# A change to a kernel

A Trainium2 kernel in raw Bass. Each change is traced through the code before it is run; then its result is given, and at the end why.

## The inputs

From the reference program:

~~~python
kernel_name = 'mk_macaron_d2_jaxref_r8_e85d33'
~~~

The reference program's inputs, by name, type and shape:

~~~text
L0_attn_x: float32 [8, 512, 256]
L0_attn_w_qkv: float32 [256, 768]
L0_attn_w_out: float32 [256, 256]
L0_attn_decay_param: float32 [16]
L0_ffn_weight: float32 [256, 256]
L0_ffn_scale: float32 [256]
L0_ffn_expert_masks: float32 [32, 256, 256]
L0_ffn_router_w: float32 [32, 256]
L1_attn_wq: float32 [256, 256]
L1_attn_bq: float32 [256]
L1_attn_wk: float32 [256, 256]
L1_attn_bk: float32 [256]
L1_attn_wv: float32 [256, 256]
L1_attn_bv: float32 [256]
L1_attn_wo: float32 [256, 256]
L1_attn_bo: float32 [256]
L1_ffn_Wa: float32 [256, 768]
L1_ffn_Wp: float32 [256, 256]
L1_ffn_w_std: float32 [16]
L1_ffn_w_rec: float32 [16]
~~~

## The kernel

This version passes the check below. Parts that the changes do not touch are left out, as marked.

~~~python
from contextlib import ExitStack
import concourse.bass as bass
from concourse import mybir
F32 = mybir.dt.float32
BF16 = mybir.dt.bfloat16
I32 = mybir.dt.int32
ALU = mybir.AluOpType
ACT = mybir.ActivationFunctionType
AX_X = mybir.AxisListType.X
P = 128
NBATCH, T, C = 8, 512, 256
TPB = T // P
NT = NBATCH * TPB
KC = C // P
H, HD = 16, 16
E = 32
NSLOT = 64
EPS = 1e-5
G = 4
NG = H // G
SLOT = 32
MASKED = -1.0e30
ROWS = 98
PARTS_Q = (0, 1, 2, 0, 1, 0)
PARTS_K = (0, 0, 0, 1, 1, 2)
def macaron_kernel(nc, x_in, dec_wqkv, dec_wout, dec_param, ffn_w, ffn_scale, ffn_masks, ffn_router,
# ... lines 27 to 29 left out
    with ctx:
        def sb(name, shape, dt=F32):
            return ctx.enter_context(nc.sbuf_tensor(name, shape, dt))
        pb = ctx.enter_context(nc.psum_tensor("pb", [P, 8, 512], F32))
        xn_dram = nc.dram_tensor("xn_dram", [NT * P, C], F32).ap()
        slots_dram = nc.dram_tensor("slots_dram", [NSLOT * P, C], F32).ap()
        x_sb = sb("x_sb", [P, NT, C])
        xn = sb("xn", [P, TPB, C])
        xnT = sb("xnT", [P, KC, T])
# ... lines 39 to 43 left out
        ident = sb("ident", [P, P])
        ident_bf = sb("ident_bf", [P, P], BF16)
        mask_ts = sb("mask_ts", [P, P], BF16)
        mask_st = sb("mask_st", [P, P], BF16)
        arena = sb("arena", [P, E * KC * C])
        w_exp = arena[:, :].rearrange("p (e n) -> p e n", e=E)
        qst = arena[:, 0:4096].bitcast(BF16)
        kst = arena[:, 4096:8192].bitcast(BF16)
        qst_h = qst.rearrange("p (h t) -> p h t", h=H)
        kst_h = kst.rearrange("p (h t) -> p h t", h=H)
        probs = arena[:, 8192:16384].rearrange("p (r g n) -> p r g n", r=2, g=G)
# ... lines 55 to 62 left out
        bias_qk = sb("bias_qk", [P, 2, KC])
        bias_v = sb("bias_v", [P, C])
        bias_o = sb("bias_o", [P, C])
# ... lines 66 to 74 left out
        class Semaphores:
            def __init__(self, name):
                self.name, self.held = name, []
            def __call__(self, n):
                self.held.append(nc.alloc_semaphore(f"{self.name}_{n}"))
# ... lines 80 to 85 left out
        def norm_stats(dve, i, mv_ready, rstd_ready):
            for t in range(TPB):
                dve.bn_stats(stats[:, t, :], x_sb[:, bass.ds(i * TPB + t, 1), :])
            dve.drain()
            for t in range(TPB):
                dve.bn_aggr(mv[:, t, :], stats[:, t, :])
            dve.drain()
            dve.tensor_scalar(var_eps[:, :], mv[:, :, 1], EPS, None, ALU.add).then_inc(mv_ready, 1)
            dve.wait_ge(rstd_ready, i + 1)
        def norm_rstd(pool, i, mv_ready, rstd_ready):
            pool.wait_ge(mv_ready, i + 1)
            pool.tensor_tensor(rstd[:, :], var_eps[:, :], powers[:, 0:TPB], ALU.pow).then_inc(rstd_ready, 1)
        def norm_apply(dve, i, xn_ready):
            for t in range(TPB):
                dve.tensor_scalar(xn[:, t, :], x_sb[:, bass.ds(i * TPB + t, 1), :].rearrange("p a c -> p (a c)"),
                                  mv[:, t, 0:1], rstd[:, t:t + 1],
                                  ALU.subtract, ALU.mult).then_inc(xn_ready, 1)
        def transpose_tokens(pe, i, xn_ready, xnT_psum):
            for t in range(TPB):
                pe.wait_ge(xn_ready, i * TPB + (t + 1))
                for k in range(KC):
                    last = pe.transpose(pb[:, k, t * P:(t + 1) * P], xn[:, t, k * P:(k + 1) * P], ident[:, :])
            last.then_inc(xnT_psum, 1)
# ... lines 109 to 212 left out
                xn_ready, xn_free, xn_stored = sem("xn_ready"), sem("xn_free"), sem("xn_stored")
                xnT_psum, xnT_ready, logits_psum, logits_copied = (sem("xnT_psum"), sem("xnT_ready"),
                                                                   sem("logits_psum"), sem("logits_copied"))
                mv_ready, rstd_ready, xn_kept = sem("mv_ready"), sem("rstd_ready"), sem("xn_kept")
# ... lines 217 to 260 left out
        def ffn_experts(name):
            with Semaphores(name) as sem, ExitStack() as bc:
# ... lines 263 to 300 left out
                gatT = bc.enter_context(nc.sbuf_tensor(f"{name}_gatT", [P, 2, KC, P], F32))
# ... lines 302 to 517 left out
        def decay_attention(name):
            with Semaphores(name) as sem, ExitStack() as bc:
# ... lines 520 to 530 left out
                mv_ready, rstd_ready, xn_ready, xn_free = (sem("mv_ready"), sem("rstd_ready"), sem("xn_ready"),
                                                           sem("xn_free"))
                xnT_psum, xnT_ready, q_psum, k_psum, v_psum = (sem("xnT_psum"), sem("xnT_ready"), sem("q_psum"),
                                                               sem("k_psum"), sem("v_psum"))
                q_read, k_read, v_read, phi_ready = sem("q_read"), sem("k_read"), sem("v_read"), sem("phi_ready")
                dots_ready, den_psum, mixed_ready, o_psum, x_added, run_ready, qkv_ready = (
# ... lines 537 to 540 left out
                def _(sp):
                    sp.dma_start(rate, dec_param).then_inc(param_loaded, 16)
                @block.gpsimd
                def _(pool):
# ... lines 545 to 558 left out
                def _(act):
# ... lines 560 to 562 left out
                    with act.Fori(0, NBATCH) as i:
                        act.wait_ge(xnT_psum, i + 1)
                        act.activation(xnT[:, :, :].rearrange("p k t -> p (k t)"),
                                       pb[:, 0:2, :].rearrange("p k t -> p (k t)"), ACT.Copy).then_inc(xnT_ready, 1)
                        act.sem_inc(xn_free, 1)
                        act.wait_ge(mixed_ready, i + 1)
                        for bank, got, rel, ex, read in ((2, q_psum, relu_q, exp_q, q_read),
                                                         (4, k_psum, relu_k, exp_k, k_read)):
                            src = pb[:, bank:bank + 2, :].rearrange("p k t -> p (k t)")
                            act.wait_ge(got, i + 1)
                            act.activation(rel, src, ACT.Relu)
                            act.activation(ex, src, ACT.Exp).then_inc(read, 1)
                @block.tensor
                def _(pe):
                    pe.sem_inc(xn_free, 1)
                    pe.sem_inc(x_added, 1)
                    pe.sem_inc(v_read, 1)
                    pe.wait_ge(consts, 1)
                    with pe.Fori(0, NBATCH) as i:
                        pe.wait_ge(x_added, i + 1)
                        transpose_tokens(pe, i, xn_ready, xnT_psum)
                        pe.wait_ge(xnT_ready, i + 1)
                        pe.wait_ge(v_read, i + 1)
                        for bank, col, done in ((2, 0, q_psum), (4, C, k_psum), (6, 2 * C, v_psum)):
                            for c in range(KC):
                                for k in range(KC):
                                    last = pe.matmul(pb[:, bank + c, :], wdec[:, k, col + c * P:col + (c + 1) * P],
                                                     xnT[:, k, :], start=(k == 0), stop=(k == KC - 1))
                            last.then_inc(done, 1)
                        pe.wait_ge(q_read, i + 1)
                        pe.wait_ge(dots_ready, i + 1)
                        for c in range(KC):
                            last = pe.matmul(pb[:, 2 + c, :], block_ones, kt(run_k)[:, c, :], start=True, stop=True)
                        last.then_inc(den_psum, 1)
                        pe.wait_ge(mixed_ready, i + 2)
                        for t in range(TPB):
                            for c in range(KC):
                                last = pe.matmul(pb[:, t // 2, (t % 2) * C:(t % 2 + 1) * C],
                                                 kt(mixed)[:, c, t * P:(t + 1) * P], wdec_out[:, c, :],
                                                 start=(c == 0), stop=(c == KC - 1))
                        last.then_inc(o_psum, 1)
                @block.vector
                def _(dve):
# ... lines 606 to 611 left out
                    for c in range(KC):
                        dve.tensor_scalar(kt(decay)[:, c, :], kt(decay)[:, c, :], rate[:, c:c + 1], None, ALU.mult)
# ... lines 614 to 616 left out
                    with dve.Fori(0, NBATCH) as i:
                        norm_stats(dve, i, mv_ready, rstd_ready)
                        dve.wait_ge(xn_free, i + 1)
                        norm_apply(dve, i, xn_ready)
                        dve.wait_ge(q_read, i + 1)
                        dve.scalar_tensor_tensor(relu_q, exp_q, 1.0, relu_q, ALU.min, ALU.add)
                        dve.wait_ge(k_read, i + 1)
                        dve.scalar_tensor_tensor(relu_k, exp_k, 1.0, relu_k, ALU.min, ALU.add)
                        dve.drain()
                        dve.wait_ge(v_psum, i + 1)
                        dve.tensor_tensor(kv, pb[:, 6:8, :].rearrange("p k t -> p (k t)"), relu_k,
                                          ALU.mult).then_inc(v_read, 1)
                        dve.tensor_tensor_scan(run_k, decay, relu_k, 0.0, ALU.mult, ALU.add)
                        dve.drain()
                        dve.tensor_tensor(run_k, run_k, relu_q, ALU.mult).then_inc(dots_ready, 1)
                        dve.tensor_tensor_scan(run_kv, decay, kv, 0.0, ALU.mult, ALU.add)
                        dve.drain().then_inc(run_ready, 1)
                        dve.wait_ge(den_psum, i + 1)
                        dve.wait_ge(qkv_ready, i + 1)
                        dve.tensor_scalar(kv, pb[:, 2:4, :].rearrange("p k t -> p (k t)"), 1e-6, None, ALU.max)
                        dve.drain()
                        dve.reciprocal(kv, kv)
                        dve.drain()
                        dve.tensor_tensor(mixed, relu_q, kv, ALU.mult).then_inc(mixed_ready, 1)
                        dve.wait_ge(o_psum, i + 1)
                        xi = x_sb[:, bass.ds(i * TPB, TPB), :].rearrange("p t c -> p (t c)")
                        dve.tensor_tensor(xi, pb[:, 0:2, :].rearrange("p k t -> p (k t)"), xi,
                                          ALU.add).then_inc(x_added, 1)
                        dve.drain()
        def score_columns(causal, half):
            if not causal:
                return [(s * 256, half * 256, 256) for s in range(TPB)]
# ... lines 649 to 659 stand in the diff
                o_t = carve(NG * T).rearrange("p (g t) -> p g t", g=NG)
                turned = carve(T)
                den = carve(T // SLOT)
# ... lines 663 to 914 stand in the diff
            return v
        def store_out():
            with ExitStack() as bc:
                stored = bc.enter_context(nc.semaphore("stored"))
                block = bc.enter_context(nc.Block())
                @block.sync
                def _(sp):
                    for b in range(NBATCH):
                        sp.dma_start(out[b * T:(b + 1) * T, :].rearrange("(t p) c -> p t c", p=P),
                                     x_sb[:, b * TPB:(b + 1) * TPB, :]).then_inc(stored, 16)
                    sp.wait_ge(stored, 16 * NBATCH)
        with Semaphores("prep") as sem, ExitStack() as bc:
            prepare(sem, bc)
        for n, layer in enumerate(layers):
            if layer == "ffn":
                ffn_route(f"r{n}")
                ffn_experts(f"e{n}")
            elif layer == "decay":
                decay_attention(f"d{n}")
            elif layer == "causal":
                attention(f"a{n}", True)
            elif layer == "full":
                attention(f"a{n}", False)
        store_out()
LAYERS = ("ffn", "decay", "ffn", "causal", "full", "causal")
def _laid_out(inp):
    import numpy as np
    H, HD, KC, P, E, C = 16, 16, 2, 128, 32, 256
    a = {k: np.asarray(v) for k, v in inp.items()}
    def chunked(w):
        return w.reshape(KC, P, -1).transpose(1, 0, 2)
    def head_minor(w):
        return w.reshape(C, 2, 8, HD).transpose(0, 1, 3, 2).reshape(C, C)
# ... lines 948 to 984 left out
def kernel(**inputs):
# ... lines 986 to 991 left out
    for name, a in _laid_out(inputs).items():
        arrays[f"in_{name}"] = a
        args.append(nc.dram_tensor(f"in_{name}", a.shape, _mybir.dt.from_np(a.dtype), kind="ExternalInput").ap())
# ... lines 995 to 998 left out
~~~

## The check

Each version is built for the chip and then run in the instruction-level simulator with its race detector on. The run must end, and the outputs must be finite and agree with the reference within bounds. A version can fail by a data race, a semaphore race, a deadlock, NaN or inf, wrong values, a read of memory that it has not written, or a refusal by the build. The simulator fills memory that was never written with NaN and refuses most reads of bytes that still belong to an earlier tile.

## Change 1, to the kernel above

~~~diff
--- before.py
+++ after.py
@@ -649,11 +649,83 @@
             if half == 0:
                 return [(0, 0, 256), (256, 128, 128)]
             return [(0, 256, 256), (256, 256, 256), (512, 256, 256), (768, 384, 128)]
+        def attention_plan(causal):
+            pv_cost, row_cost = (0.3, 0.2) if causal else (0.5, 0.22)
+            def items(rows, offset):
+                out = []
+                for r in rows:
+                    out.append(("row", offset, r))
+                    if r % 16 == 1 and r > 16:
+                        out.append(("turn_max", offset, r // 16 - 1))
+                    if r == NROWS - 1:
+                        out.append(("turn_max", offset, NG - 1))
+                return out
+            prologue = [("norm", 0)] + [("turn_x", 0, k) for k in range(KC)]
+            for n in range(NQK):
+                prologue.append(("project", 0, n))
+                if n:
+                    prologue.append(("second", 0, n - 1))
+            prologue += [("second", 0, NQK - 1), ("value", 0, 0), ("value", 0, 1)] + items(range(EARLY), 0)
+            def body(last):
+                base = []
+                def pv(slot):
+                    n, s = divmod(slot - 5, 4)
+                    if slot >= 5 and s < len(score_columns(causal, n % 2)):
+                        base.append(("pv", n, s))
+                        if n % 2 and s == 3:
+                            base.append(("divide", n // 2))
+                for u in range(NUNITS):
+                    pv(u)
+                    base.append(("unit", u))
+                    if not last:
+                        if u == 2:
+                            base.append(("norm", 1))
+                        if u in (6, 7):
+                            base.append(("turn_x", 1, u - 6))
+                        if u in (9, 11, 13, 15):
+                            base.append(("project", 1, (u - 9) // 2))
+                        if u in (11, 13, 15, 17):
+                            base.append(("second", 1, (u - 11) // 2))
+                for slot in range(NUNITS, NUNITS + 5):
+                    pv(slot)
+                if not last:
+                    base += [("value", 1, 0), ("value", 1, 1)]
+                base += [("out", 0, 0), ("out", 0, 1)]
+                cost = {"unit": 0.43, "pv": pv_cost, "turn_x": 0.43, "project": 1.7, "value": 1.7, "out": 3.4}
+                rows = items(range(EARLY, NROWS), 0) + ([] if last else items(range(EARLY), 1))
+                until = sum(cost.get(s[0], 0) for s in base)
+                if last:
+                    until *= 0.6
+                plan, spent, put = [], 0.0, 0
+                for step in base:
+                    while put < len(rows) and put <= len(rows) * spent / until:
+                        plan.append(rows[put])
+                        put += 1
+                    plan.append(step)
+                    spent += cost.get(step[0], 0)
+                return plan + rows[put:]
+            return prologue, body(False), body(True)
+        NQK = 2 * KC
+        NROWS = H * TPB
+        NUNITS = H * 2
+        EARLY = 30
+        RING = (4, 5, 7)
+        IN_RING = ("row", "turn_max", "turn_x", "project", "value", "out")
         def attention(name, causal):
             w, w_out = (wcau, wcau_out) if causal else (wfull, wfull_out)
+            prologue, steady, final = attention_plan(causal)
+            def ring_numbers(plan):
+                out, n, d = [], 0, 0
+                for step in plan:
+                    out.append((n, d))
+                    n += step[0] in IN_RING
+                    d += step[0] in IN_RING and step[0] != "turn_x"
+                return out, n, d
+            _, ring_pro, read_pro = ring_numbers(prologue)
+            _, ring_all, read_all = ring_numbers(steady)
+            assert ring_pro % len(RING) == 0 and ring_all % len(RING) == 0
             with Semaphores(name) as sem, ExitStack() as bc:
                 carve = carver()
-                NQK = 2 * KC
                 parts = [carve(NQK * T // 2, BF16).rearrange("p (n t) -> p n t", n=NQK) for _ in range(3)]
                 rest = carve(NQK * T).rearrange("p (n t) -> p n t", n=NQK)
                 v_aug = carve(TPB * H * SLOT).rearrange("p (s h d) -> p s h d", s=TPB, h=H)
@@ -663,252 +735,295 @@
                 row_max = carve(NG * 16).rearrange("p (g n) -> p g n", g=NG)
                 shift_hi = carve(NG * P // 2, BF16).rearrange("p (g n) -> p g n", g=NG)
                 shift_lo = carve(NG * P // 2, BF16).rearrange("p (g n) -> p g n", g=NG)
-                mv_ready, rstd_ready, xn_ready, xn_free = (sem("mv_ready"), sem("rstd_ready"), sem("xn_ready"),
-                                                           sem("xn_free"))
-                xnT_psum, xnT_ready, proj_psum, v_psum = sem("xnT_psum"), sem("xnT_ready"), sem("proj_psum"), sem("v_psum")
-                part0, rest_ready, part1, part2 = sem("part0"), sem("rest_ready"), sem("part1"), sem("part2")
+                mv_ready, rstd_ready, xn_ready = sem("mv_ready"), sem("rstd_ready"), sem("xn_ready")
+                ring_full = sem("ring_full")
+                ring_read = sem("ring_read")
+                xnT_ready = sem("xnT_ready")
+                part0, part1, part2 = sem("part0"), sem("part1"), sem("part2")
                 stacked = [sem(f"stacked{c}") for c in range(KC)]
-                v_ready, aug_set = sem("v_ready"), sem("aug_set")
-                rows_psum, rows_read, maxT_psum, shift_ready = (sem("rows_psum"), sem("rows_read"), sem("maxT_psum"),
-                                                                sem("shift_ready"))
+                aug_set, shift_ready = sem("aug_set"), sem("shift_ready")
                 shifted = [sem(f"shifted{g}") for g in range(NG)]
                 unit_psum, unit_exp, pv_psum, pv_read = sem("unit_psum"), sem("unit_exp"), sem("pv_psum"), sem("pv_read")
-                o_ready = sem("o_ready")
-                o_psum, x_added, x_biased, scores_done = sem("o_psum"), sem("x_added"), sem("x_biased"), sem("scores_done")
+                o_ready, x_biased = sem("o_ready"), sem("x_biased")
                 block = bc.enter_context(nc.Block())
-                NR = H * TPB
-                NU = H * 2
+                def run(engine, steps):
+                    steps(prologue, 0, 0, 0, [])
+                    with engine.Fori(0, NBATCH - 1) as i:
+                        steps(steady, i, i * ring_all + ring_pro, i * read_all + read_pro, steady)
+                    i = NBATCH - 1
+                    steps(final, i, i * ring_all + ring_pro, i * read_all + read_pro, steady)
                 @block.gpsimd
                 def _(pool):
                     pool.memset(kst[96:98, :], 1.0)
                     pool.drain()
                     pool.memset(v_aug[:, :, :, HD:SLOT], 1.0)
                     pool.drain().then_inc(aug_set, 1)
-                    with pool.Fori(0, NBATCH) as i:
-                        norm_rstd(pool, i, mv_ready, rstd_ready)
-                        for n in range(NQK):
-                            pool.wait_ge(part1, NQK * i + (n + 1))
-                            pool.tensor_tensor(parts[2][:, n, :], rest[:, n, :], parts[1][:, n, :],
-                                               ALU.subtract).then_inc(part2, 1)
-                        if not causal:
-                            pool.wait_ge(xn_ready, TPB * i + TPB)
-                            xi = x_sb[:, bass.ds(i * TPB, TPB), :]
-                            pool.tensor_tensor(xi, xi, bias_o[:, :].unsqueeze(1).broadcast_to([P, TPB, C]),
-                                               ALU.add).then_inc(x_biased, 1)
+                    def steps(plan, i, ring0, read0, before):
+                        for step in plan:
+                            b = i + step[1]
+                            if step[0] == "norm":
+                                norm_rstd(pool, b, mv_ready, rstd_ready)
+                            if step[0] == "second":
+                                n = step[2]
+                                pool.wait_ge(part1, NQK * b + (n + 1))
+                                pool.tensor_tensor(parts[2][:, n, :], rest[:, n, :], parts[1][:, n, :],
+                                                   ALU.subtract).then_inc(part2, 1)
+                                if n == NQK - 1 and not causal:
+                                    pool.wait_ge(xn_ready, TPB * b + TPB)
+                                    xi = x_sb[:, bass.ds(b * TPB, TPB), :]
+                                    pool.tensor_tensor(xi, xi, bias_o[:, :].unsqueeze(1).broadcast_to([P, TPB, C]),
+                                                       ALU.add).then_inc(x_biased, 1)
+                    run(pool, steps)
                 @block.sync
                 def _(sp):
-                    with sp.Fori(0, NBATCH) as i:
-                        batch_no = sp.snap(i + 1)
-                        first_part = sp.snap(NQK * i + 1)
-                        sp.wait_ge(scores_done, batch_no)
-                        for n in range(NQK):
-                            c, is_k = n // 2, n % 2
-                            stack, order = (kst, PARTS_K) if is_k else (qst, PARTS_Q)
-                            for part, done in ((0, part0), (1, part1), (2, part2)):
-                                sp.wait_ge(done, first_part if n == 0 else NQK * i + (n + 1))
-                                for slot, p in enumerate(order):
-                                    if p == part:
-                                        sp.dma_start(stack[slot * HD:(slot + 1) * HD, c * 4096:(c + 1) * 4096],
-                                                     parts[part][:, n, :]).then_inc(stacked[c], 16)
-                        for g in range(NG):
-                            sp.wait_ge(shift_ready, NG * i + (g + 1))
-                            for row, src in ((96, shift_hi), (97, shift_lo)):
-                                sp.dma_start(qst[row:row + 1, g * 2048:(g + 1) * 2048],
-                                             src[0:16, g, :]).then_inc(shifted[g], 16)
+                    def stack_chunk(b, n):
+                        c, is_k = n // 2, n % 2
+                        stack, order = (kst, PARTS_K) if is_k else (qst, PARTS_Q)
+                        for part, done in ((0, part0), (1, part1), (2, part2)):
+                            sp.wait_ge(done, NQK * b + (n + 1))
+                            for slot, p in enumerate(order):
+                                if p == part:
+                                    sp.dma_start(stack[slot * HD:(slot + 1) * HD, c * 4096:(c + 1) * 4096],
+                                                 parts[part][:, n, :]).then_inc(stacked[c], 16)
+                    def store_shift(b, g):
+                        sp.wait_ge(shift_ready, NG * b + (g + 1))
+                        for row, src in ((96, shift_hi), (97, shift_lo)):
+                            sp.dma_start(qst[row:row + 1, g * 2048:(g + 1) * 2048],
+                                         src[0:16, g, :]).then_inc(shifted[g], 16)
+                    for n in range(NQK):
+                        stack_chunk(0, n)
+                    store_shift(0, 0)
+                    with sp.Fori(0, NBATCH - 1) as i:
+                        b = sp.snap(i + 1)
+                        next_q, next_k = sp.snap(NQK * i + (NQK + 1)), sp.snap(NQK * i + (NQK + 3))
+                        half_done, all_done = sp.snap(NUNITS * i + NUNITS // 2), sp.snap(NUNITS * i + NUNITS)
+                        store_shift(i, 1)
+                        store_shift(i, 2)
+                        sp.wait_ge(part0, next_q)
+                        sp.wait_ge(unit_psum, half_done)
+                        stack_chunk(b, 0)
+                        store_shift(i, 3)
+                        stack_chunk(b, 1)
+                        store_shift(b, 0)
+                        sp.wait_ge(part0, next_k)
+                        sp.wait_ge(unit_psum, all_done)
+                        stack_chunk(b, 2)
+                        stack_chunk(b, 3)
+                    for g in range(1, NG):
+                        store_shift(NBATCH - 1, g)
+                    for g in range(NG):
+                        sp.wait_ge(shifted[g], 32 * NBATCH)
                 @block.scalar
                 def _(act):
-                    with act.Fori(0, NBATCH) as i:
-                        act.wait_ge(xnT_psum, i + 1)
-                        act.activation(xnT[:, :, :].rearrange("p k t -> p (k t)"),
-                                       pb[:, 0:2, :].rearrange("p k t -> p (k t)"), ACT.Copy).then_inc(xnT_ready, 1)
-                        act.sem_inc(xn_free, 1)
-                        for n in range(NQK):
-                            act.wait_ge(proj_psum, NQK * i + (n + 1))
-                            if causal:
-                                act.activation(parts[0][:, n, :], pb[:, 2 + n, :], ACT.Copy).then_inc(part0, 1)
-                            else:
-                                act.activation(parts[0][:, n, :], pb[:, 2 + n, :], ACT.Identity,
-                                               bias=bias_qk[:, n % 2, n // 2:n // 2 + 1]).then_inc(part0, 1)
-                            if n:
-                                act.wait_ge(rest_ready, NQK * i + n)
-                                act.activation(parts[1][:, n - 1, :], rest[:, n - 1, :], ACT.Copy).then_inc(part1, 1)
-                        act.wait_ge(rest_ready, NQK * i + NQK)
-                        act.activation(parts[1][:, NQK - 1, :], rest[:, NQK - 1, :], ACT.Copy).then_inc(part1, 1)
-                        for u in range(NU):
-                            half, hh = (u // G) % 2, u % G
-                            cols = score_columns(causal, half)
-                            width = cols[-1][0] + cols[-1][2]
-                            act.wait_ge(unit_psum, NU * i + (u + 1))
-                            bank = 2 * (u % 2)
-                            act.activation(probs[:, (u // G) % 2, hh, 0:width],
-                                           pb[:, bank:bank + 2, :].rearrange("p k t -> p (k t)")[:, 0:width],
-                                           ACT.Exp, scale=HD ** -0.5).then_inc(unit_exp, 1)
+                    def steps(plan, i, ring0, read0, before):
+                        numbers, _, _ = ring_numbers(plan)
+                        for step, (j, d) in zip(plan, numbers):
+                            if step[0] == "turn_x":
+                                act.wait_ge(ring_full, ring0 + (j + 1))
+                                act.activation(xnT[:, step[2], :], pb[:, RING[j % 3], :], ACT.Copy).then_inc(xnT_ready, 1)
+                            elif step[0] == "project":
+                                n = step[2]
+                                act.wait_ge(ring_full, ring0 + (j + 1))
+                                if causal:
+                                    act.activation(parts[0][:, n, :], pb[:, RING[j % 3], :], ACT.Copy).then_inc(part0, 1)
+                                else:
+                                    act.activation(parts[0][:, n, :], pb[:, RING[j % 3], :], ACT.Identity,
+                                                   bias=bias_qk[:, n % 2, n // 2:n // 2 + 1]).then_inc(part0, 1)
+                            elif step[0] == "second":
+                                at = plan.index(("project", step[1], step[2]))
+                                act.wait_ge(ring_read, read0 + (numbers[at][1] + 1))
+                                n = step[2]
+                                act.activation(parts[1][:, n, :], rest[:, n, :], ACT.Copy).then_inc(part1, 1)
+                            elif step[0] == "unit":
+                                u = step[1]
+                                half, hh = (u // G) % 2, u % G
+                                off, _, m = score_columns(causal, half)[-1]
+                                act.wait_ge(unit_psum, NUNITS * i + (u + 1))
+                                bank = 2 * (u % 2)
+                                act.activation(probs[:, (u // G) % 2, hh, 0:off + m],
+                                               pb[:, bank:bank + 2, :].rearrange("p k t -> p (k t)")[:, 0:off + m],
+                                               ACT.Exp, scale=HD ** -0.5).then_inc(unit_exp, 1)
+                    run(act, steps)
                 @block.tensor
                 def _(pe):
-                    pe.sem_inc(xn_free, 1)
-                    pe.sem_inc(x_added, 1)
-                    pe.sem_inc(scores_done, 1)
+                    pe.sem_inc(pv_read, 1)
                     pe.wait_ge(aug_set, 1)
-                    def row(i, r):
-                        h, t = r // TPB, r % TPB
-                        if r % TPB == 0:
-                            pe.wait_ge(stacked[h // 8], 192 * i + 192)
-                        if r >= 2:
-                            pe.wait_ge(rows_read, NR * i + (r - 1))
-                        width = P * (t + 1) if causal else T
-                        bank = 4 + r % 2
-                        last = pe.matmul(pb[:, bank, 0:width], qst_h[0:96, h, t * P:(t + 1) * P],
-                                         kst_h[0:96, h, 0:width], start=True, stop=not causal)
-                        if causal:
-                            last = pe.matmul(pb[:, bank, t * P:(t + 1) * P], ident_bf[:, :], mask_ts[:, :],
-                                             start=False, stop=True)
-                        last.then_inc(rows_psum, 1)
-                    def transpose_max(i, g):
-                        pe.wait_ge(rows_read, NR * i + 16 * (g + 1))
-                        pe.transpose(pb[0:16, 7, 0:P], row_max[:, g, :], ident[:, :]).then_inc(maxT_psum, 1)
-                    def unit(i, u):
-                        g, half, hh = u // 8, (u // G) % 2, u % G
-                        h = g * G + hh
-                        if u % 8 == 0:
-                            pe.wait_ge(shifted[g], 32 * i + 32)
-                        if u >= 2:
-                            pe.wait_ge(unit_exp, NU * i + (u - 1))
-                        cols = score_columns(causal, half)
-                        flat = pb[:, 2 * (u % 2):2 * (u % 2) + 2, :].rearrange("p k t -> p (k t)")
-                        for s, (off, q0, n) in enumerate(cols):
-                            diagonal = causal and q0 <= s * P
-                            last = pe.matmul(flat[:, off:off + n], kst_h[0:ROWS, h, s * P:(s + 1) * P],
-                                             qst_h[0:ROWS, h, q0:q0 + n], start=True, stop=not diagonal)
-                            if diagonal:
-                                at = off + s * P - q0
-                                last = pe.matmul(flat[:, at:at + P], ident_bf[:, :], mask_st[:, :],
-                                                 start=False, stop=True)
-                        last.then_inc(unit_psum, 1)
-                    def values(i, n):
-                        g, half = n // 2, n % 2
-                        pe.wait_ge(unit_exp, NU * i + G * (n + 1))
-                        if half == 0 and g > 0:
-                            pe.wait_ge(pv_read, NG * i + g)
-                        cols = score_columns(causal, half)
-                        for s, (off, q0, m) in enumerate(cols):
-                            for hh in range(G):
-                                last = pe.matmul(pb[hh * SLOT:(hh + 1) * SLOT, 6, q0:q0 + m],
-                                                 v_aug[:, s, g * G + hh, :], probs[:, n % 2, hh, off:off + m],
-                                                 start=(s == 0), stop=(s == len(cols) - 1))
-                        if half == 1:
-                            last.then_inc(pv_psum, 1)
-                    with pe.Fori(0, NBATCH) as i:
-                        pe.wait_ge(x_added, i + 1)
-                        transpose_tokens(pe, i, xn_ready, xnT_psum)
-                        pe.wait_ge(xnT_ready, i + 1)
-                        for n in range(NQK):
-                            c, is_k = n // 2, n % 2
-                            for k in range(KC):
-                                last = pe.matmul(pb[:, 2 + n, :], w[:, k, is_k, c * P:(c + 1) * P], xnT[:, k, :],
-                                                 start=(k == 0), stop=(k == KC - 1))
-                            last.then_inc(proj_psum, 1)
-                        for t in range(TPB):
-                            for k in range(KC):
-                                last = pe.matmul(pb[:, 6 + t // 2, (t % 2) * C:(t % 2 + 1) * C],
-                                                 xnT[:, k, t * P:(t + 1) * P], w[:, k, 2, :],
-                                                 start=(k == 0), stop=(k == KC - 1))
-                        last.then_inc(v_psum, 1)
-                        pe.wait_ge(rest_ready, NQK * i + NQK)
-                        pe.wait_ge(v_ready, i + 1)
-                        LEAD = 6
-                        emitted = 0
-                        done_groups = 0
-                        for u in range(NU):
-                            target = min(NR, 16 + LEAD + 2 * u)
-                            while emitted < target:
-                                row(i, emitted)
-                                emitted += 1
-                                if emitted >= 16 * (done_groups + 1) + 2:
-                                    transpose_max(i, done_groups)
-                                    done_groups += 1
-                            if emitted == NR and done_groups < NG:
-                                transpose_max(i, done_groups)
-                                done_groups += 1
-                            unit(i, u)
-                            if u >= 5 and u % 4 == 1:
-                                values(i, (u - 5) // 4)
-                        pe.sem_inc(scores_done, 1)
-                        values(i, 2 * NG - 1)
-                        for t in range(TPB):
-                            if t == 0:
+                    def ring_bank(j, ring0, read0, numbers, plan, before):
+                        k, source, r0 = j - 3, plan, read0
+                        if k < 0 and not before:
+                            return RING[j % 3]
+                        if k < 0:
+                            items = [s for s in before if s[0] in IN_RING]
+                            step, reads = items[k], None
+                            after = sum(1 for s in items[len(items) + k + 1:] if s[0] != "turn_x")
+                            assert step[0] != "turn_x"
+                            pe.wait_ge(ring_read, read0 - after)
+                        else:
+                            at = [n for n, s in enumerate(plan) if s[0] in IN_RING][k]
+                            if plan[at][0] == "turn_x":
+                                pe.wait_ge(xnT_ready, KC * (before_batch[0] + plan[at][1]) + (plan[at][2] + 1))
+                            else:
+                                pe.wait_ge(ring_read, read0 + (numbers[at][1] + 1))
+                        return RING[j % 3]
+                    before_batch = [0]
+                    def steps(plan, i, ring0, read0, before):
+                        numbers, _, _ = ring_numbers(plan)
+                        before_batch[0] = i
+                        for step, (j, d) in zip(plan, numbers):
+                            kind = step[0]
+                            if kind in IN_RING:
+                                bank = ring_bank(j, ring0, read0, numbers, plan, before)
+                                b = i + step[1]
+                            if kind == "row":
+                                r = step[2]
+                                h, t = r // TPB, r % TPB
+                                if r % 32 == 0:
+                                    pe.wait_ge(stacked[h // 8], 192 * b + 192)
+                                width = P * (t + 1) if causal else T
+                                last = pe.matmul(pb[:, bank, 0:width], qst_h[0:96, h, t * P:(t + 1) * P],
+                                                 kst_h[0:96, h, 0:width], start=True, stop=not causal)
+                                if causal:
+                                    last = pe.matmul(pb[:, bank, t * P:(t + 1) * P], ident_bf[:, :], mask_ts[:, :],
+                                                     start=False, stop=True)
+                            elif kind == "turn_max":
+                                g = step[2]
+                                at = [n for n, s in enumerate(plan) if s == ("row", step[1], 16 * g + 15)]
+                                if at:
+                                    pe.wait_ge(ring_read, read0 + (numbers[at[0]][1] + 1))
+                                last = pe.transpose(pb[0:16, bank, 0:P], row_max[:, g, :], ident[:, :])
+                            elif kind == "turn_x":
+                                k = step[2]
+                                for t in range(TPB):
+                                    pe.wait_ge(xn_ready, TPB * b + (t + 1))
+                                    last = pe.transpose(pb[:, bank, t * P:(t + 1) * P], xn[:, t, k * P:(k + 1) * P],
+                                                        ident[:, :])
+                            elif kind == "project":
+                                n = step[2]
+                                pe.wait_ge(xnT_ready, KC * b + KC)
+                                c, is_k = n // 2, n % 2
+                                for k in range(KC):
+                                    last = pe.matmul(pb[:, bank, :], w[:, k, is_k, c * P:(c + 1) * P], xnT[:, k, :],
+                                                     start=(k == 0), stop=(k == KC - 1))
+                            elif kind == "value":
+                                for t in (2 * step[2], 2 * step[2] + 1):
+                                    for k in range(KC):
+                                        last = pe.matmul(pb[:, bank, (t % 2) * C:(t % 2 + 1) * C],
+                                                         xnT[:, k, t * P:(t + 1) * P], w[:, k, 2, :],
+                                                         start=(k == 0), stop=(k == KC - 1))
+                            elif kind == "out":
                                 pe.wait_ge(o_ready, NG * i + NG)
-                            for g in range(NG):
-                                last = pe.matmul(pb[:, t // 2, (t % 2) * C:(t % 2 + 1) * C],
-                                                 o_t[:, g, t * P:(t + 1) * P], w_out[:, g, :],
-                                                 start=(g == 0), stop=(g == NG - 1))
-                        last.then_inc(o_psum, 1)
+                                for t in (2 * step[2], 2 * step[2] + 1):
+                                    for g in range(NG):
+                                        last = pe.matmul(pb[:, bank, (t % 2) * C:(t % 2 + 1) * C],
+                                                         o_t[:, g, t * P:(t + 1) * P], w_out[:, g, :],
+                                                         start=(g == 0), stop=(g == NG - 1))
+                            elif kind == "unit":
+                                u = step[1]
+                                g, half, hh = u // 8, (u // G) % 2, u % G
+                                h = g * G + hh
+                                if u % 8 == 0:
+                                    pe.wait_ge(shifted[g], 32 * i + 32)
+                                if u >= 2:
+                                    pe.wait_ge(unit_exp, NUNITS * i + (u - 1))
+                                flat = pb[:, 2 * (u % 2):2 * (u % 2) + 2, :].rearrange("p k t -> p (k t)")
+                                for s, (off, q0, m) in enumerate(score_columns(causal, half)):
+                                    diagonal = causal and q0 <= s * P
+                                    last = pe.matmul(flat[:, off:off + m], kst_h[0:ROWS, h, s * P:(s + 1) * P],
+                                                     qst_h[0:ROWS, h, q0:q0 + m], start=True, stop=not diagonal)
+                                    if diagonal:
+                                        at = off + s * P - q0
+                                        last = pe.matmul(flat[:, at:at + P], ident_bf[:, :], mask_st[:, :],
+                                                         start=False, stop=True)
+                                last.then_inc(unit_psum, 1)
+                            elif kind == "pv":
+                                n, s = step[1], step[2]
+                                g, half = n // 2, n % 2
+                                cols = score_columns(causal, half)
+                                off, q0, m = cols[s]
+                                if s == 0:
+                                    pe.wait_ge(unit_exp, NUNITS * i + G * (n + 1))
+                                    if half == 0:
+                                        pe.wait_ge(pv_read, NG * i + (g + 1))
+                                for hh in range(G):
+                                    end = pe.matmul(pb[hh * SLOT:(hh + 1) * SLOT, 6, q0:q0 + m],
+                                                    v_aug[:, s, g * G + hh, :], probs[:, n % 2, hh, off:off + m],
+                                                    start=(s == 0), stop=(s == len(cols) - 1))
+                                if half == 1 and s == len(cols) - 1:
+                                    end.then_inc(pv_psum, 1)
+                            if kind in IN_RING:
+                                last.then_inc(ring_full, 1)
+                    run(pe, steps)
                 @block.vector
                 def _(dve):
-                    def row_maxima(i, r):
-                        t = r % TPB
-                        width = P * (t + 1) if causal else T
-                        dve.wait_ge(rows_psum, NR * i + (r + 1))
-                        dve.tensor_reduce(row_max[:, r // 16, r % 16:r % 16 + 1], pb[:, 4 + r % 2, 0:width],
-                                          AX_X, ALU.max).then_inc(rows_read, 1)
-                    def shift(i, g):
-                        dve.wait_ge(maxT_psum, NG * i + (g + 1))
-                        dve.tensor_scalar(shift_hi[0:16, g, :], pb[0:16, 7, 0:P], -1.0, None, ALU.mult)
-                        dve.drain()
-                        dve.scalar_tensor_tensor(shift_lo[0:16, g, :], pb[0:16, 7, 0:P], -1.0, shift_hi[0:16, g, :],
-                                                 ALU.mult, ALU.subtract).then_inc(shift_ready, 1)
-                    def divide(i, g):
-                        dve.drain()
-                        dve.wait_ge(pv_psum, NG * i + (g + 1))
-                        dve.transpose(turned, pb[:, 6, :]).then_inc(pv_read, 1)
-                        dve.drain()
-                        t3 = turned.rearrange("p (b r) -> p b r", r=SLOT)
-                        dve.reciprocal(den, t3[:, :, HD])
-                        dve.drain()
-                        dve.tensor_tensor(t3[:, :, 0:HD], t3[:, :, 0:HD],
-                                          den.unsqueeze(2).broadcast_to([P, T // SLOT, HD]), ALU.mult)
-                        dve.drain()
-                        dve.transpose(o_t[:, g, :], turned).then_inc(o_ready, 1)
                     dve.wait_ge(aug_set, 1)
-                    with dve.Fori(0, NBATCH) as i:
-                        norm_stats(dve, i, mv_ready, rstd_ready)
-                        dve.wait_ge(xn_free, i + 1)
-                        norm_apply(dve, i, xn_ready)
-                        for n in range(NQK):
-                            dve.wait_ge(part0, NQK * i + (n + 1))
-                            if causal:
-                                dve.tensor_tensor(rest[:, n, :], pb[:, 2 + n, :], parts[0][:, n, :],
-                                                  ALU.subtract).then_inc(rest_ready, 1)
-                            else:
-                                dve.scalar_tensor_tensor(rest[:, n, :], pb[:, 2 + n, :],
-                                                         bias_qk[:, n % 2, n // 2:n // 2 + 1], parts[0][:, n, :],
-                                                         ALU.add, ALU.subtract).then_inc(rest_ready, 1)
-                        dve.wait_ge(v_psum, i + 1)
-                        for t in range(TPB):
-                            src = pb[:, 6 + t // 2, (t % 2) * C:(t % 2 + 1) * C].rearrange("p (h d) -> p h d", h=H)
-                            if causal:
-                                last = dve.tensor_copy(v_aug[:, t, :, 0:HD], src)
-                            else:
-                                last = dve.tensor_tensor(v_aug[:, t, :, 0:HD], src,
-                                                         bias_v[:, :].rearrange("p (h d) -> p h d", h=H), ALU.add)
-                        last.then_inc(v_ready, 1)
-                        g_done = 0
-                        for r in range(NR):
-                            row_maxima(i, r)
-                            if r + 1 >= 16 * (g_done + 1) + 4:
-                                shift(i, g_done)
-                                g_done += 1
-                            if r % 16 == 11 and r > 32:
-                                divide(i, r // 16 - 2)
-                        shift(i, NG - 1)
-                        for g in range(NG - 2, NG):
-                            divide(i, g)
-                        dve.wait_ge(o_psum, i + 1)
-                        if not causal:
-                            dve.wait_ge(x_biased, i + 1)
-                        xi = x_sb[:, bass.ds(i * TPB, TPB), :].rearrange("p t c -> p (t c)")
-                        dve.scalar_tensor_tensor(xi, pb[:, 0:2, :].rearrange("p k t -> p (k t)"),
-                                                 0.5 if causal else 1.0, xi, ALU.mult, ALU.add).then_inc(x_added, 1)
-                        dve.drain()
+                    def steps(plan, i, ring0, read0, before):
+                        numbers, _, _ = ring_numbers(plan)
+                        for step, (j, d) in zip(plan, numbers):
+                            kind, bank = step[0], RING[j % 3]
+                            if kind in IN_RING and kind != "turn_x":
+                                b = i + step[1]
+                                if kind == "project":
+                                    dve.wait_ge(part0, NQK * b + (step[2] + 1))
+                                    if before:
+                                        dve.wait_ge(part2, NQK * b)
+                                else:
+                                    dve.wait_ge(ring_full, ring0 + (j + 1))
+                            if kind == "norm":
+                                norm_stats(dve, i + step[1], mv_ready, rstd_ready)
+                                norm_apply(dve, i + step[1], xn_ready)
+                            elif kind == "row":
+                                r = step[2]
+                                width = P * (r % TPB + 1) if causal else T
+                                dve.tensor_reduce(row_max[:, r // 16, r % 16:r % 16 + 1], pb[:, bank, 0:width],
+                                                  AX_X, ALU.max).then_inc(ring_read, 1)
+                            elif kind == "turn_max":
+                                g = step[2]
+                                dve.tensor_scalar(shift_hi[0:16, g, :], pb[0:16, bank, 0:P], -1.0, None, ALU.mult)
+                                dve.drain()
+                                dve.scalar_tensor_tensor(shift_lo[0:16, g, :], pb[0:16, bank, 0:P], -1.0,
+                                                         shift_hi[0:16, g, :], ALU.mult,
+                                                         ALU.subtract).then_inc(ring_read, 1)
+                                dve.drain().then_inc(shift_ready, 1)
+                            elif kind == "project":
+                                n = step[2]
+                                if causal:
+                                    dve.tensor_tensor(rest[:, n, :], pb[:, bank, :], parts[0][:, n, :],
+                                                      ALU.subtract).then_inc(ring_read, 1)
+                                else:
+                                    dve.scalar_tensor_tensor(rest[:, n, :], pb[:, bank, :],
+                                                             bias_qk[:, n % 2, n // 2:n // 2 + 1], parts[0][:, n, :],
+                                                             ALU.add, ALU.subtract).then_inc(ring_read, 1)
+                            elif kind == "value":
+                                half = step[2]
+                                src = pb[:, bank, :].rearrange("p (s h d) -> p s h d", s=2, h=H)
+                                for t in range(2):
+                                    dst = v_aug[:, 2 * half + t, :, 0:HD]
+                                    if causal:
+                                        last = dve.tensor_copy(dst, src[:, t, :, :])
+                                    else:
+                                        last = dve.tensor_tensor(dst, src[:, t, :, :],
+                                                                 bias_v[:, :].rearrange("p (h d) -> p h d", h=H), ALU.add)
+                                last.then_inc(ring_read, 1)
+                            elif kind == "divide":
+                                g = step[1]
+                                dve.drain()
+                                dve.wait_ge(pv_psum, NG * i + (g + 1))
+                                dve.transpose(turned, pb[:, 6, :]).then_inc(pv_read, 1)
+                                dve.drain()
+                                t3 = turned.rearrange("p (b r) -> p b r", r=SLOT)
+                                dve.reciprocal(den, t3[:, :, HD])
+                                dve.drain()
+                                dve.tensor_tensor(t3[:, :, 0:HD], t3[:, :, 0:HD],
+                                                  den.unsqueeze(2).broadcast_to([P, T // SLOT, HD]), ALU.mult)
+                                dve.drain()
+                                dve.transpose(o_t[:, g, :], turned).then_inc(o_ready, 1)
+                            elif kind == "out":
+                                if not causal:
+                                    dve.wait_ge(x_biased, i + 1)
+                                xi = x_sb[:, bass.ds(i * TPB + 2 * step[2], 2), :].rearrange("p t c -> p (t c)")
+                                dve.scalar_tensor_tensor(xi, pb[:, bank, :], 0.5 if causal else 1.0, xi,
+                                                         ALU.mult, ALU.add).then_inc(ring_read, 1)
+                    run(dve, steps)
         def sbuf_ring(bc, name, what, n):
             return bc.enter_context(nc.sbuf_tensor(f"{name}_{what}", [P, n, C], F32))
         def shifted_eq(v):
~~~

### Trace

1. The diff, in order.
- `attention_plan` is new. It builds one step list for the prologue, a steady body and a final body; the placement of `row` and `turn_max` steps follows a cost model.
- New constants: NQK=4, NROWS=64, NUNITS=32, EARLY=30, RING=(4,5,7). `ring_numbers` counts ring uses and reads.
- Semaphores: `ring_full`, `ring_read` replace the per-stage ones; `xn_free`, `x_added`, `scores_done`, `rest_ready`, `v_ready` go.
- Pool: norm, `parts[2]` and the `x_sb` bias, by plan.
- SP: `stack_chunk` and `store_shift`, next-batch work moved into the current trip.
- Activation engine: `xnT`, `parts[0]`, `parts[1]`, `probs`.
- PE: ring banks 4, 5, 7, units in banks 0-3, pv in bank 6.
- Vector: `rest`, `row_max`, shifts, `v_aug`, `o_t`, `x_sb`.

2. Ring arithmetic. The prologue holds 2 `turn_x`, 4 `project`, 2 `value`, rows 0-29 and one `turn_max` (at r=17): 39 entries. Steady holds 2+4+2+2+64+4 = 78. Both divide by 3, so the asserts hold. For k<0, `pe.wait_ge(ring_read, read0 - after)` names one of the last three entries of the earlier plan. The prologue ends in rows 27, 28, 29; steady ends in values, outs or rows. None is `turn_x`, so the count names the right reader.

3. Does a bank get rewritten while read? A `project` bank is read by both the activation engine and Vector. Vector reads after `part0`, and its `ring_read` increment comes last, so the next PE user is behind both. A `turn_x` bank is covered by `xnT_ready`. That ordering closes.

4. With `xn_free` gone, is `xn` overwritten early? Norm of batch i+1 follows u=2. By then Vector has passed `ring_full` waits for entries after the old `turn_x`, and the Trainium skill's tensor-engine page states that matmuls start and complete in program order. The old reads are finished.

5. Do `parts` or `rest` get overwritten under the stacking DMAs? `project` 0 of batch i+1 sits after u=9. In steady, rows 30, 31 and 32 are placed before unit 3 or so, and row 32 waits `stacked[1]`; row 0 waited `stacked[0]`. `ring_full` carries this to the activation engine. For `rest`, `dve.wait_ge(part2, NQK * b)` covers the pool's read.

6. Does SP overwrite `qst`/`kst` in use? Chunk 0 covers heads 0-7, used by units 0-15, and `half_done` is 32i+16. Chunk 1 waits for 32i+32. The shift row for g=0 of batch i+1 depends on row 17 of that batch, itself behind the chunk-0 stack. These are ordered.

7. `probs` and bank 6. pv group n ends by slot 4n+8, placed before unit 4n+8, whose `unit_psum` releases the activation write to the same `probs` half. Bank 6 is protected by `pv_read`, seeded with 1, so g=1 waits 2 after the first divide. Units 0 and 1 of a new trip rely on the preceding pv n=7 wait for `unit_exp` 32i+32. These hold.

8. Question: does each `turn_max` g precede unit 8g in the plan? PE executes `if u % 8 == 0: pe.wait_ge(shifted[g], 32 * i + 32)`. `shifted[g]` rises only from `store_shift`, which waits `shift_ready`, which Vector raises after PE's own `turn_max` g. PE must therefore issue `turn_max` g first.

9. Positions in `rows`: rows 30-33 take indices 0-3, `turn_max` 1 index 4, rows 34-49 indices 5-20, `turn_max` 2 index 21, rows 50-63 indices 22-35, `turn_max` 3 index 36. Steady adds 31 entries, for 68; final stops at 37.

10. Steady causal. Total cost is 32*0.43=13.76, plus 24 pv at 0.3 = 7.2, turn_x 0.86, project 6.8, value 3.4, out 6.8: 38.82. Limits `68*spent/until`:
- Before unit 8: spent 3.44+0.6+0.86=4.90, limit 8.6, at least 4.
- Before unit 16: 6.88+2.4+0.86+6.8=16.94, limit 29.7, at least 21.
- Before unit 24: 10.32+4.2+0.86+6.8=22.18, limit 38.9, at least 36.
Steady full, total 47.62: before unit 24, 27.98 gives 40.0; before unit 16, 20.54 gives 29.3. The steady trips proceed.

11. Final causal. Of the steps with a cost, `base` has only units, pv and out: 13.76+7.2+6.8 = 27.76, and `until *= 0.6` makes 16.656.
- Before unit 8: 3.44+0.6=4.04, limit 8.97; `turn_max` 1 is placed.
- Before unit 16: 16 units give 6.88. pv slots 5-16 give n=0 two, n=1 four, n=2 two (half 0 has two columns sets), so 8*0.3=2.4. Spent 9.28; 37*9.28/16.656 = 20.6. The test `put <= 20.6` admits index 20 (row 49) and stops at 21. `turn_max` 2 comes after unit 16.
- Before unit 24: 14.52 gives 32.3, below 36; `turn_max` 3 is late too.

12. Follow it on the engines in batch 7, i=7. PE reaches unit 16 and waits `shifted[2] >= 256`. Seven batches gave 224. The last 32 need `store_shift(7, 2)`, which waits `shift_ready >= 31`. Batches 0-6 gave 28, and `turn_max` 0 and 1 of batch 7 give 30. The 31st needs `turn_max` 2, standing behind the blocked wait in PE's stream. Vector waits on `ring_full` for it, SP waits on `shift_ready`: a closed cycle.

13. Can another increment meet that wait? Each `store_shift(b, 2)` adds exactly two 16s to `shifted[2]`, and batch 7's are the only ones left. None can. The full layer has the same late third shift: total 36.56*0.6=21.936; before unit 24, 20.32 gives a limit of 34.3, below 36.

14. Weighing. The orderings in steps 3-7 close, and no race was found before the last batch. The cycle in step 12 depends only on the static plan, hence occurs on every schedule, first in the first causal layer's final body. The forecast is a hang of PE at unit 16 of batch 7.

Verdict before the run: it deadlocks (chance of passing: 3 in 100).

### Result

The version deadlocked.

~~~text
DeadlockException: Deadlock detected!
simulate(): machine quiescent with 18 timeline(s) still parked — deadlock:
  core 0 I-2328: parked on SemWait { wait: SyncWait { sync_type: semaphore, id: 112, ant_name: Some("a3_shift_ready"), wait_mode: sem_ge_imm, wait_value: Some(31), wait_reg: None }, receive_overhead_ns: 0 }
  core 0 I-2573: parked on SemWait { wait: SyncWait { sync_type: semaphore, id: 117, ant_name: Some("a3_unit_psum"), wait_mode: sem_ge_imm, wait_value: Some(241), wait_reg: None }, receive_overhead_ns: 8 }
  core 0 I-3774: parked on SemWait { wait: SyncWait { sync_type: semaphore, id: 115, ant_name: Some("a3_shifted2"), wait_mode: sem_ge_imm, wait_value: Some(256), wait_reg: None }, receive_overhead_ns: 12 }
[cut]
~~~

## Trying a fix

Steps 11-12 found it. `a3_shifted2` >= 256 is PE at unit 16 of batch 7, `a3_shift_ready` >= 31 is SP's `store_shift(7, 2)`, and `a3_unit_psum` >= 241 is the activation engine. Each `turn_max` g must be forced ahead of unit 8g, whatever the cost estimate gives.

~~~diff
--- before.py
+++ after.py
@@ -699,5 +699,8 @@
                 plan, spent, put = [], 0.0, 0
                 for step in base:
-                    while put < len(rows) and put <= len(rows) * spent / until:
+                    due = 0
+                    if step[0] == "unit" and step[1] % 8 == 0 and step[1] > 0:
+                        due = rows.index(("turn_max", 0, step[1] // 8)) + 1
+                    while put < len(rows) and (put < due or put <= len(rows) * spent / until):
                         plan.append(rows[put])
                         put += 1
~~~

Units 8, 16 and 24 now follow entries 4, 21 and 36 of `rows` in every body, the full layer's late third shift included. Steady plans already met this and stay as they were, and the ring counts of 39 and 78 are unchanged. The forced entries keep their order, and their waits name earlier steps. A race or wrong value first reached after this unit in the final body remains the main risk, but none was found. Chance of passing: 88 in 100.

The patched version passed the check.

The run confirms that forcing the order ends the deadlock; the patched version was not run on a chip. The patch cures the fault and keeps the change. In the final plans, `turn_max` 3 of both layer kinds and the causal `turn_max` 2 now stand immediately before the unit that waits for their shift, so no other PE step lies between to overlap that path. A smaller factor in `until *= 0.6` would place them earlier.

## Why change 1 failed

The deciding rule, from the code, is that PE must issue a shift's transpose before it waits for that shift. In the earlier passing kernel the same wait stood, but `target` put 54 rows before unit 16, and `transpose_max` 2 followed row 49. The Trainium skill's page on hangs lists unsatisfiable waits as a cause, so a chip would hang too (not run).

The trace in hindsight. The forecast was right. Steps 8, 11 and 12 decided it, and their numbers recount. The further late shifts in steps 11 and 13 also recount (32.3 and 34.3 against 36) but were not seen in the failing run, which stopped before them; the patched version forces them into order as well. That version's pass shows no failure in the check from the orderings of steps 3 to 7, which the deadlocked run had not taken to the end.

To carry over. When a static plan places producer steps by a cost model in the same in-order stream as a wait that depends on them, compute each producer's position against its wait in every plan, the final one included.
